# A change to a kernel

A Trainium2 kernel in Tile. Each change is traced through the code before it is run; then its result is given, and at the end why.

## The kernel

This version passes the check below. Parts that the changes do not touch are left out, as marked.

~~~python
import math
from contextlib import ExitStack
import concourse.bass as bass
import concourse.tile as tile
from concourse import mybir
from concourse._compat import with_exitstack
F32 = mybir.dt.float32
BF16 = mybir.dt.bfloat16
U32 = mybir.dt.uint32
I32 = mybir.dt.int32
AF = mybir.ActivationFunctionType
ALU = mybir.AluOpType
AX = mybir.AxisListType
ET = mybir.EngineType
P = 128
# ... lines 16 to 42 stand in the diff
    tc: tile.TileContext,
    x: bass.AP,
    w_lat: bass.AP,
    w_le3: bass.AP,
    expert_w: bass.AP,
    basis: bass.AP,
    golay_t: bass.AP,
    square: bass.AP,
    orders: bass.AP,
    rows: bass.AP,
    out: bass.AP,
):
    nc = tc.nc
    E = x.shape[-1]
    H = E // 2
    NE = expert_w.shape[0]
    L = w_lat.shape[2] - NE
    KC = E // P
    TPT = 4
    BLK = TPT * P
    xf = x.rearrange("b s e -> (b s) e")
    of = out.rearrange("b s e -> (b s) e")
    N = xf.shape[0]
    NT = N // P
    NB = N // BLK
    EPS = 1e-5
# ... lines 69 to 82 stand in the diff
    w_sb = const.tile([P, NE, KC, E], F32, name="w_sb")
    p1 = ExitStack()
    front = p1.enter_context(tc.tile_pool(name="front", bufs=2))
    xin = p1.enter_context(tc.tile_pool(name="xin", bufs=5))
    work = p1.enter_context(tc.tile_pool(name="work", bufs=2))
    sp = p1.enter_context(tc.tile_pool(name="sp", bufs=1))
    small = p1.enter_context(tc.tile_pool(name="small", bufs=3))
    mid = p1.enter_context(tc.tile_pool(name="mid", bufs=1))
    p1c = p1.enter_context(tc.tile_pool(name="p1c", bufs=1))
    cs = p1c.tile([P, X + Q], F32, name="cs")
    cd = p1c.tile([P, X + Q], F32, name="cd")
    cm = p1c.tile([P, 2, X + H], F32, name="cm")
    negb = p1c.tile([P, L], F32, name="negb")
# ... lines 96 to 114 stand in the diff
        nc.sync.dma_start(
            out=xt, in_=xf[b * BLK : (b + 1) * BLK, :].rearrange("(p j) e -> p j e", p=P)
        )
        return xt
    def rsqrt_ops(pool, var, n: int, name: str, to):
# ... lines 120 to 122 left out
        ops = [
            lambda: nc.vector.tensor_scalar(v, var(), EPS, None, ALU.add),
            lambda: nc.vector.tensor_scalar(
                y.bitcast(I32), v.bitcast(I32), -0.5, 1597463007.0, ALU.mult, ALU.add
            ),
        ]
        for i in range(3):
            ops += [
                lambda: nc.vector.tensor_mul(t, y, y),
                lambda: nc.vector.scalar_tensor_tensor(t, t, -0.5, v, ALU.mult, ALU.mult),
# ... lines 133 to 169 left out
    def constants():
        v, g = nc.vector, nc.gpsimd
        ki = sp.tile([P, KC], I32, name="ki")
        g.iota(ki[:, 0:2], pattern=[[2, 2]], base=0, channel_multiplier=4)
        g.iota(ki[:, 2:4], pattern=[[2 * P, 2]], base=1, channel_multiplier=2)
        g.iota(tok, pattern=[[BLK, NB], [1, TPT]], base=0, channel_multiplier=TPT)
        kf = sp.tile([P, KC], F32, name="kf")
        v.tensor_copy(kf, ki)
        kr = sp.tile([P, KC], F32, name="kr")
        v.tensor_scalar(kr, kf, -1.0, float(E), ALU.mult, ALU.add)
        st.ka = sp.tile([P, KC], F32, name="ka")
        v.tensor_tensor(st.ka, kf, kr, ALU.min)
        v.tensor_scalar(st.ka, st.ka, 1.0 / E, 1e-8, ALU.mult, ALU.add)
        st.lx = sp.tile([P, len(scales)], F32, name="lx_sb")
        for i, x_ in enumerate(lx):
# ... lines 185 to 191 stand in the diff
        v.memset(eps, EPS)
        for r in recs:
            v.memset(r, 0.0)
            v.memset(bits_of(r)[:, :, L : L + 1], 1.0)
    def clear_lists():
        nc.gpsimd.memset(zero, 0)
        nl = NPAIR * N // P // 512
        nc.gpsimd.dma_start(
            out=lists.rearrange("(p a n) o -> p a (n o)", p=P, a=nl),
            in_=zero.unsqueeze(1).to_broadcast([P, nl, 512]),
        )
    def setup():
        v = nc.vector
        hst = sp.tile([P, 2, 6], F32, name="hd_st")
        mv = sp.tile([P, 2, 2], F32, name="hd_mv")
        r = sp.tile([P, 2], F32, name="hd_r")
# ... lines 208 to 219 left out
        cnt = sp.tile([P, len(scales)], F32, name="cnt")
# ... lines 221 to 243 left out
        den = n * sum(x_ * x_ for x_ in lx) - sum(lx) ** 2
# ... lines 245 to 263 left out
        ph = sp.tile([P, KC], F32, name="ph")
# ... lines 265 to 277 left out
        for c in range(KC):
            n_ = Q if c < 2 else H
# ... lines 280 to 302 left out
        pw = ps_g.tile([P, 512], F32, name="pg")[:, 0 : KC * L].rearrange(
            "p (c n) -> p c n", n=L
        )
# ... lines 306 to 321 left out
    def setup_code():
        v = nc.vector
        term = sp.tile([96, E], BF16, name="term")
        ops = [
# ... lines 326 to 330 left out
            lambda: v.tensor_scalar(wh[:, 0:H], wl[:, 0:H], 0.5, None, ALU.mult),
# ... lines 332 to 334 left out
        for k in (1, 2):
            ops += [
# ... lines 337 to 342 left out
        ops += [
            lambda: v.tensor_scalar(negb, bel_r, -1.0, None, ALU.mult),
            lambda: v.tensor_copy(ht_b, ht),
            lambda: v.tensor_copy(ident_b, ident),
            lambda: v.tensor_copy(tri_b, tri),
# ... lines 348 to 355 stand in the diff
    NG = NT // GT
    AHEAD_S, AHEAD_L = 11, 17
    PBUFS = AHEAD_S + 1
    PAIRED = NT - 4 * GT
    rounds = [(t, 2 * GT) for t in range(0, PAIRED, 2 * GT)]
    rounds += [(t, GT) for t in range(PAIRED, NT - GT, GT)]
    rounds += [(NT - GT, TPT), (NT - TPT, TPT)]
    xts = {}
    ps_t = p1.enter_context(tc.tile_pool(name="ps_t", bufs=2, space=PSUM))
    ps_g = p1.enter_context(tc.tile_pool(name="ps_g", bufs=2, space=PSUM))
    ps_y = p1.enter_context(tc.tile_pool(name="ps_y", bufs=2, space=PSUM))
    pys = [ps_y.tile([P, 2, 512], F32, name=f"py{i}", bufs=1) for i in range(2)]
# ... lines 368 to 379 stand in the diff
        return rec.bitcast(BF16)[:, :, BITS : BITS + 32]
    groups = [Group() for _ in range(NG)]
    for s in range(NG):
        groups[s].rec = recs[(s // 2) % 3][:, (s % 2) * GT : (s % 2 + 1) * GT, :]
    st = Group()
    ps, pms, pmts, ybs = {}, {}, {}, {}
    def total(g: int):
        k, j = groups[g // GT], g % GT
        if j == 0:
            k.sum = small.tile([P, GT], F32, name="sum")
# ... lines 390 to 392 left out
        ps[g] = front.tile([P, H], F32, name="pp", bufs=PBUFS)
        nc.vector.scalar_tensor_tensor(
            ps[g], xr[:, 0:H], 1.0, xr[:, H:E], ALU.mult, ALU.add,
            accum_out=k.sum[:, j : j + 1],
# ... lines 397 to 406 left out
    def spread(g: int):
        k, j = groups[g // GT], g % GT
        no = small.tile([P, E], BF16, name="no", bufs=2)
        nc.scalar.activation(
            no, xts[g // TPT][:, g % TPT, :], AF.Square, bias=k.sum[:, j : j + 1],
            scale=-float(E), accum_out=k.sq2[:, j : j + 1],
        )
    def scale(s: int):
# ... lines 415 to 442 left out
    def transpose(g: int):
        pm = pms.pop(g)
        pt = ps_t.tile([P, KC, P], F32, name="pt")
        for c in range(KC):
            nc.tensor.transpose(pt[:, c, :], pm[c // 2][:, c % 2 * P : (c % 2 + 1) * P], ident)
        pmts[g] = front.tile([P, KC, P], F32, name="pmt", bufs=2)
        nc.scalar.copy(pmts[g], pt)
# ... lines 450 to 457 left out
        py = pys[g % 2]
# ... lines 459 to 475 left out
    def take_ex(b: int, first: int = 0, past: int = TPT):
# ... lines 477 to 480 left out
        elif a + first == 0:
            k.wide = front.tile([P, 2 * GT, X], F32, name="ex")
# ... lines 483 to 485 left out
    def code(s: int):
# ... lines 487 to 492 left out
        def turn_bits(h):
            if h == 0:
                k.bt = small.tile([L, GT, P], BF16, name="bt", bufs=2)
            pg = ps_g.tile([P, 512], F32, name="pg")[0:L].rearrange("l (j t) -> l j t", t=P)
# ... lines 497 to 501 left out
        def syndrome():
            k.pg = ps_g.tile([P, 512], F32, name="pg")[:, 0 : GT * 12].rearrange(
# ... lines 504 to 535 left out
    def route(n: int):
        t0, S = rounds[n]
        SN = [P, S, NE]
        st = Group()
        def new(name, shape, dt=F32):
            full = [P, {S: 2 * GT}.get(shape[1], shape[1])] + list(shape[2:])
            made = small.tile(full, dt, name=name, bufs=4 if name == "dst" else 1)
            return made[:, 0 : shape[1]]
        def wide(a):
            return a.unsqueeze(2).to_broadcast(SN)
        rv = rev.unsqueeze(1).to_broadcast(SN)
        v = nc.vector
        def begin():
# ... lines 549 to 555 stand in the diff
            v.tensor_tensor(st.pb, st.ex[:, :, L:X], wide(st.mx), ALU.subtract)
            nc.scalar.activation(st.pb, st.pb, AF.Exp)
        def total():
            st.sm = new("sm", [P, S])
            v.tensor_reduce(st.sm, st.pb, AX.X, ALU.add)
        def largest(src, hot):
            def b():
# ... lines 563 to 569 stand in the diff
                v.tensor_tensor(getattr(st, hot), rv, wide(st.at), ALU.is_equal)
            return [b, lambda: v.tensor_mul(st.eq, st.eq, rv), d, e]
        def rest():
            st.pr = new("pr", SN)
            v.scalar_tensor_tensor(
                st.pr, st.hot1, -1e30, st.ex[:, :, L:X], ALU.mult, ALU.add
            )
        def second():
            st.mx = new("m", [P, S])
            v.tensor_reduce(st.mx, st.pr, AX.X, ALU.max)
        final = n + 1 == len(rounds)
        ops = [begin] if final else [begin, shift]
        ops += largest(lambda: st.ex[:, :, L:X], "hot1")
        if final:
            ops += [shift]
        ops += [rest, second] + largest(lambda: st.pr, "hot2")
# ... lines 586 to 604 stand in the diff
        def pair(d, at):
            if d == 1:
                st.oh = new("oh", [P, S, NPAIR], BF16)
            v.tensor_mul(
                st.oh[:, :, at : at + NE - d], st.sel[:, :, 0 : NE - d], st.sel[:, :, d:NE]
            )
        at = 0
        for d in range(1, NE):
            ops.append(lambda d=d, at=at: pair(d, at))
            at += NE - d
        A = S // 4
        def quads():
            st.q4 = small.tile([P, 4, NPAIR], BF16, name="q4", bufs=1)[:, 0:A]
            with nc.allow_low_precision("counts up to 4"):
                v.tensor_reduce(
                    st.q4, st.oh.rearrange("p (a b) k -> p a k b", b=4), AX.X, ALU.add
                )
        def rank():
            pr = ps_g.tile([P, 512], F32, name="pg")[:, 0 : S * NPAIR]
            pr = st.pk = pr.rearrange("p (s k) -> p s k", k=NPAIR)
# ... lines 625 to 652 left out
        def place():
            st.pl = new("pl", [P, S, NPAIR])
            v.tensor_mul(st.pl, st.pk, st.oh)
        def where():
            st.dst = new("dst", [P, S], I32)
            with nc.allow_low_precision("whole numbers"):
                v.tensor_reduce(st.dst, st.pl, AX.X, ALU.add)
        def scatter(j):
            dma = nc.gpsimd.indirect_dma_start(
                out=lists,
                out_offset=bass.IndirectOffsetOnAxis(ap=st.dst[:, j : j + 1], axis=0),
                in_=tok[:, t0 + j : t0 + j + 1],
                in_offset=None,
                bounds_check=NPAIR * N - 1,
                oob_is_err=False,
            )
            tc.declare_no_dep(dma.ins, group="lists", reason="rows of their own")
            tc.add_to_no_dep_group("lists", dma.ins)
# ... lines 671 to 680 stand in the diff
        ranks += [more, lambda: v.tensor_add(cum, cum, st.mo)]
        if final:
            return ops + [None, rank, quads] + ranks + [None] + chances + weights
        ops += [quads, None, rank] + chances + weights
        ops += [lambda: put_records(t0, S)] if t0 + GT < NT else []
        return ops + ranks
    def load_expert(e: int):
# ... lines 688 to 764 stand in the diff
            done = 0
            while routes and done < n:
                op = routes.pop(0)
                if op is None:
                    return
                op()
                done += 1
        def throw(n):
            for _ in range(min(n, len(scatters))):
                scatters.pop(0)()
        def steps(ops, n):
            for _ in range(min(n, len(ops))):
                ops.pop(0)()
# ... lines 778 to 786 stand in the diff
        totals, spreads = list(range(GT, NT)), list(range(GT, NT))
        for g in range(-2, NT):
            if (g + AHEAD_L) % TPT == 0 and 4 <= (g + AHEAD_L) // TPT < NB:
                xts[(g + AHEAD_L) // TPT] = load_block((g + AHEAD_L) // TPT)
            if g == 2:
# ... lines 792 to 796 left out
            if g == NT - 1:
                take_ex(NB - 1, 0, TPT - 1)
            if g + 2 < NT:
                fold(g + 2)
            level()
            steps(scales, 1)
# ... lines 803 to 814 left out
            if g % GT == 1 and g > 1:
                now = code(g // GT - 1)
# ... lines 817 to 821 left out
            if now:
                now.pop(0)()
            if g < PAIRED:
                push(4)
            elif g < NT - TPT:
                push(7)
            else:
                for _ in range(3):
# ... lines 830 to 832 left out
        bits, turn_a, turn_b, syndrome, correct = last
        assert not routes and not scales
        routes += route(len(rounds) - 1)
        push(99)
        push(99)
# ... lines 838 to 875 stand in the diff
            out_offset=None,
            in_=src,
            in_offset=bass.IndirectOffsetOnAxis(ap=idx, axis=0),
# ... lines 879 to 996 stand in the diff
            in_=k.x,
            in_offset=None,
            bounds_check=N - 1,
            oob_is_err=False,
# ... lines 1001 to 1065 stand in the diff
    L0_attn_b_el,
    L0_attn_W_le,
    L0_attn_b_le,
    L0_ffn_router_w,
    L0_ffn_expert_weights,
):
    import numpy as np
    import concourse.bacc as bacc
    from concourse.bass_utils import run_bass_kernel_spmd
    E = L0_attn_x.shape[-1]
    N = L0_attn_x.shape[0] * L0_attn_x.shape[1]
    NE = L0_ffn_expert_weights.shape[0]
    k = np.arange(E)
    turn = 2.0 * np.pi * ((k[:, None] * k[None, :]) % E) / E
    basis = ((np.cos(turn) + np.sin(turn)) / np.sqrt(E)).astype(np.float32)
    basis = np.concatenate([basis[k::n, : E // 2] for k, n in ((0, 4), (2, 4), (1, 2))])
# ... lines 1082 to 1085 left out
    golay_t = np.zeros((24, 12), np.float32)
    golay_t[:12] = [[float(v) for v in r] for r in words]
    golay_t[12:] = np.eye(12)
    square = np.stack([np.eye(P), np.triu(np.ones((P, P)), 1)], axis=1).astype(np.float32)
    w_lat = np.concatenate([np.asarray(L0_attn_W_el), np.asarray(L0_ffn_router_w).T], axis=1)
    w_lat = w_lat.reshape(E // P, P, -1).transpose(1, 0, 2)
# ... lines 1092 to 1116 stand in the diff
        "w_lat": w_lat,
        "w_le3": w_le3.reshape(96, E),
        "expert_w": L0_ffn_expert_weights,
        "basis": basis,
        "golay_t": golay_t,
        "square": square,
        "orders": orders,
        "rows": rows.astype(np.float32),
    }
    arrays = {f"in_{n}": np.ascontiguousarray(a) for n, a in arrays.items()}
    nc = bacc.Bacc("TRN2", target_bir_lowering=False, num_devices=1)
    args = [
        nc.dram_tensor(n, a.shape, mybir.dt.from_np(a.dtype), kind="ExternalInput").ap()
        for n, a in arrays.items()
    ]
    out = nc.dram_tensor("out", L0_attn_x.shape, F32, kind="ExternalOutput").ap()
# ... lines 1133 to 1136 left out
~~~

## The check

Each version is built for the chip and then run in the instruction-level simulator with its race detector on. The run must end, and the outputs must be finite and agree with the reference within bounds. A version can fail by a data race, a semaphore race, a deadlock, NaN or inf, wrong values, a read of memory that it has not written, or a refusal by the build. The simulator fills memory that was never written with NaN and refuses most reads of bytes that still belong to an earlier tile. Tile gives a tile its slot at its first write; tiles of one tag take their slots in the order in which the code first writes them, while other ready work may be reordered; a deadlock over slots is found when the kernel is built. The race detector takes semaphore waits and drains, with what follows from them, as order. Queue order serves between TensorE's matmuls and transposes, except in the row-tile case below; on another engine it does not order a compute instruction's write after an earlier compute instruction's read, whatever the distance. It also counts as data races, when nothing orders them, two engines on one PSUM bank and 32-partition quadrant, reads included; two matmuls from different row tiles of one tiling mode into one bank and quadrant; and two Pool instructions in which different Q7 cores both read or both write the same 16 partitions, the cores being counted from each operand's start partition. A wait on an engine's compute instruction covers its earlier compute instructions. Most reads of SBUF or PSUM bytes last written under another tensor's name are refused, padding included.

## Change 1, to the kernel above

~~~diff
--- before.py
+++ after.py
@@ -16,27 +16,11 @@
 PSUM = bass.MemoryType.PSUM
 DRAM = bass.MemoryType.DRAM
 NPAIR = 28
-RING = 16
 META = 28
 BITS = 24
 IN_RANGE = "worked out on the chip from counts that add up to the number of tokens"
-def pair_path(ne=8):
-    pairs = [(a, b) for a in range(ne) for b in range(a + 1, ne)]
-    path, used = [(0, 1)], {(0, 1)}
-    def go():
-        if len(path) == len(pairs):
-            return True
-        for p in pairs:
-            if p not in used and set(p) & set(path[-1]):
-                path.append(p)
-                used.add(p)
-                if go():
-                    return True
-                path.pop()
-                used.discard(p)
-        return False
-    assert go()
-    return path
+def pairs_of(ne=8):
+    return [(a, a + d) for d in range(1, ne) for a in range(ne - d)]
 @with_exitstack
 def kernel_body(
     ctx: ExitStack,
@@ -69,14 +53,16 @@
     X = L + NE
     Q = E // 4
     WY = X + H
-    NI = 2 * NT + NPAIR - 1
-    NIP = (NI + 3) // 4 * 4
+    NREST = NPAIR - 1
+    NPURE = NT - NREST
+    NITEM = 2 * NREST + NE - 1
     const = ctx.enter_context(tc.tile_pool(name="const", bufs=1))
     bt = ctx.enter_context(tc.tile_pool(name="bt", bufs=1))
     dram = ctx.enter_context(tc.tile_pool(name="dram", bufs=1, space=DRAM))
     lists = dram.tile([NPAIR * N, 1], I32, name="lists")
     recd = dram.tile([N, META], F32, name="recd")
     yd = dram.tile([N, E], F32, name="yd")
+    ed = dram.tile([NITEM * P, E], F32, name="ed")
     ident = const.tile([P, P], F32, name="ident")
     ident_b = const.tile([P, P], BF16, name="ident_b")
     wle3 = const.tile([96, E], BF16, name="wle3")
@@ -96,19 +82,24 @@
     tri = p1c.tile([P, P], F32, name="tri")
     tri_b = p1c.tile([P, P], BF16, name="tri_b")
     ones_b = p1c.tile([P, P], BF16, name="ones_b")
+    ones_f = p1c.tile([1, P], F32, name="ones_f")
     iota_e = p1c.tile([P, NE], F32, name="iota_e")
     cum = p1c.tile([P, NPAIR], BF16, name="cum")
     tok = p1c.tile([P, NT], I32, name="tok")
     eps = p1c.tile([P, 1], F32, name="eps")
-    ord_sb = p1c.tile([NPAIR, 3 * NPAIR], F32, name="ord_sb")
+    NR = 6 * NPAIR + 2 * NPAIR
+    ord_sb = p1c.tile([NPAIR, orders.shape[1]], F32, name="ord_sb")
+    upto_o = ord_sb[:, 0:NPAIR]
+    uptoid_o = ord_sb[:, 0 : 2 * NPAIR]
+    at = 2 * NPAIR
+    len_o = ord_sb[:, at : at + 2 * NE]
+    at += 2 * NE
+    rows_o = ord_sb[:, at : at + 4 * NR].rearrange("p (a n) -> p a n", a=4)
     row_sb = p1c.tile([P, rows.shape[0]], F32, name="row_sb")
     base_r = row_sb[:, 0:NPAIR]
-    dbase_r = row_sb[:, NPAIR : 2 * NPAIR]
-    mem_r = row_sb[:, 2 * NPAIR : (2 + NE) * NPAIR].rearrange("p (e k) -> p e k", e=NE)
-    at = (2 + NE) * NPAIR
-    cnt_r = row_sb[:, at : at + 512]
-    upto_r = row_sb[:, at + 512 : at + 512 + NE * NE].rearrange("p (a b) -> p a b", a=NE)
-    bel_r = row_sb[:, at + 512 + NE * NE :]
+    steplo_r = row_sb[:, NPAIR : 2 * NPAIR]
+    stephi_r = row_sb[:, 2 * NPAIR : 3 * NPAIR]
+    bel_r = row_sb[:, 3 * NPAIR :]
     ht_b = p1c.tile([L, 12], BF16, name="ht_b")
     def load_block(b: int):
         xt = xin.tile([P, TPT, E], F32, name="xt")
@@ -185,7 +176,8 @@
             v.memset(st.lx[:, i : i + 1], x_)
         v.memset(ones_b, 1.0)
         v.memset(cum, 0.0)
-        v.memset(wring, 0.0)
+        v.memset(ones_f, 1.0)
+        nc.gpsimd.memset(ioff, 0)
         for e in range(NE):
             v.memset(iota_e[:, e : e + 1], float(e))
         v.tensor_scalar(rev, iota_e, -1.0, float(NE), ALU.mult, ALU.add)
@@ -348,8 +340,6 @@
             lambda: v.tensor_copy(base_b, base_r[0:1, :]),
             lambda: v.tensor_copy(tf, ti),
             lambda: v.tensor_copy(qf, qi),
-            lambda: v.tensor_scalar(vi, vi, 16 * RING - 1, None, ALU.bitwise_and),
-            lambda: v.tensor_scalar(ve, vi, -NONE, None, ALU.add),
         ]
         return ops
     GT = 2 * TPT
@@ -368,12 +358,9 @@
     recs = [p1c.tile([P, 2 * GT, META], F32, name=f"rec{i}") for i in range(3)]
     rev = p1c.tile([P, NE], F32, name="rev")
     base_b = p1c.tile([1, NPAIR], BF16, name="base_b")
-    ti = mid.tile([P, 2], I32, name="ti")
-    tf = mid.tile([P, 2], F32, name="tf")
-    qi = mid.tile([P, NT], I32, name="qi")
-    vi = mid.tile([P, NE], I32, name="vi")
-    ve = mid.tile([P, NE], BF16, name="ve")
-    NONE = 16.0 * ((NT - 1) % RING) + NE
+    ti = mid.tile([P, 1], I32, name="ti")
+    tf = mid.tile([P, 1], F32, name="tf")
+    qi = mid.tile([P, NITEM], I32, name="qi")
     class Group:
         pass
     def bits_of(rec):
@@ -549,7 +536,7 @@
             s, j = t0 // GT, t0 % GT
             st.ex = (groups[s].wide if t0 < PAIRED else groups[s].ex)[:, j : j + S]
             st.rec = recs[(t0 // (2 * GT)) % 3][:, t0 % (2 * GT) : t0 % (2 * GT) + S, :]
-            st.mx = new("mx", [P, S])
+            st.mx = st.m1 = new("mx", [P, S])
             v.tensor_reduce(st.mx, st.ex[:, :, L:X], AX.X, ALU.max)
         def shift():
             st.pb = new("pb", SN)
@@ -563,7 +550,8 @@
                 st.eq = new("eq", SN)
                 v.tensor_tensor(st.eq, src(), wide(st.mx), ALU.is_equal)
             def d():
-                st.at = new("at", [P, S])
+                st.at = new("at" + hot, [P, S])
+                setattr(st, "at" + hot, st.at)
                 v.tensor_reduce(st.at, st.eq, AX.X, ALU.max)
             def e():
                 setattr(st, hot, new(hot, SN))
@@ -586,19 +574,19 @@
         def chosen():
             st.sel = new("sel", SN, BF16)
             v.tensor_add(st.sel, st.hot1, st.hot2)
-        def probs():
-            st.sp = new("sp", SN)
-            v.tensor_mul(st.sp, st.pb, st.sel)
-        def norm_of():
+        def behind():
+            st.p2 = new("p2", [P, S])
+            v.tensor_tensor(st.p2, st.mx, st.m1, ALU.subtract)
+            nc.scalar.activation(st.p2, st.p2, AF.Exp)
+        def den_of():
             st.den = new("den", [P, S])
-            v.tensor_reduce(st.den, st.sp, AX.X, ALU.add)
-        ops += [chosen]
+            v.tensor_add(st.den, st.sm, st.p2)
+        ops += [chosen, behind]
         chances = [
             total,
             lambda: v.reciprocal(st.sm, st.sm),
-            lambda: v.tensor_mul(st.pb, st.pb, wide(st.sm)),
-            probs,
-            norm_of,
+            lambda: v.tensor_mul(st.p2, st.p2, st.sm),
+            den_of,
             lambda: v.tensor_scalar(st.den, st.den, 1e-6, None, ALU.add),
             lambda: v.reciprocal(st.den, st.den),
         ]
@@ -671,10 +659,26 @@
         def more():
             st.mo = small.tile([P, NPAIR], F32, name="mo", bufs=1)
             v.tensor_reduce(st.mo, st.q4.rearrange("p a k -> p k a"), AX.X, ALU.add)
+        def weigh():
+            st.w1 = new("w1", [P, S])
+            v.tensor_mul(st.w1, st.sm, st.den)
+            st.w2 = new("w2", [P, S])
+            v.tensor_mul(st.w2, st.p2, st.den)
+        def biases():
+            v.tensor_mul(st.sm, st.sm, st.w1)
+            v.tensor_mul(st.p2, st.p2, st.w2)
+        def swap():
+            st.lo = new("lo", [P, S])
+            v.tensor_tensor(st.lo, st.athot1, st.athot2, ALU.is_gt)
+            v.tensor_sub(st.den, st.w1, st.w2)
         weights = [
-            lambda: v.tensor_mul(st.rec[:, :, 0:NE], st.sp, wide(st.den)),
-            lambda: v.tensor_mul(st.sp, st.sp, st.rec[:, :, 0:NE]),
-            lambda: v.tensor_reduce(st.rec[:, :, 9], st.sp, AX.X, ALU.add),
+            weigh,
+            biases,
+            lambda: v.tensor_add(st.rec[:, :, 9], st.sm, st.p2),
+            swap,
+            lambda: v.tensor_mul(st.lo, st.lo, st.den),
+            lambda: v.tensor_add(st.rec[:, :, 0], st.w2, st.lo),
+            lambda: v.tensor_sub(st.rec[:, :, 1], st.w1, st.lo),
         ]
         ranks = [None, place, where]
         ranks += [lambda: scatters.extend(lambda j=j: scatter(j) for j in range(S))]
@@ -688,77 +692,126 @@
         nc.sync.dma_start(
             out=w_sb[:, e, :, :], in_=expert_w[e].rearrange("(c p) o -> p c o", p=P)
         )
-    G = 16
-    addrs = {}
-    qf = bt.tile([P, NT], F32, name="qf")
-    begin = bt.tile([P, NPAIR], F32, name="begin")
-    step = bt.tile([P, NPAIR], F32, name="step")
-    woff = bt.tile([1, NIP], I32, name="woff")
-    slot = bt.tile([1, NIP], I32, name="slot")
-    wcol = bt.tile([1, NIP], I32, name="wcol")
-    wring = bt.tile([P, RING * 16], F32, name="wring")
+    qf = bt.tile([P, NITEM], F32, name="qf")
+    toks = bt.tile([P, NPURE], I32, name="toks")
+    woff = bt.tile([1, 2 * P], I32, name="woff")
+    ioff = bt.tile([1, 64], I32, name="ioff")
+    row_r = bt.tile([P, NR], F32, name="row_r")
+    adr_i = bt.tile([P, NITEM], I32, name="adr_i")
+    adr_r = bt.tile([P, 3, NREST], I32, name="adr_r")
     md = Group()
-    def bounds_a():
+    MAGIC = 12582912.0
+    def floors(to, src, shift):
+        nc.vector.tensor_scalar(to, src, shift, 1.0 / P, ALU.add, ALU.mult)
+        nc.vector.tensor_scalar(to, to, MAGIC, -MAGIC, ALU.add, ALU.add)
+    def whole_a():
         pc = ps_g.tile([P, 512], F32, name="pg")[0:NPAIR, 0:P]
         nc.tensor.matmul(pc, cum, ones_b, start=True, stop=True)
+        md.full = mid.tile([NPAIR, P], F32, name="full")
+        floors(md.full, pc, 0.5 - P / 2)
         md.cnt = mid.tile([NPAIR, P], F32, name="cntk")
         nc.vector.tensor_copy(md.cnt, pc)
-    def bounds_b():
-        po = ps_g.tile([P, 512], F32, name="pg")[:, 0 : 3 * NPAIR]
-        nc.tensor.matmul(po, md.cnt, ord_sb, start=True, stop=True)
-        nc.vector.tensor_copy(begin, po[:, 0:NPAIR])
-        md.off = mid.tile([P, 2 * NPAIR], F32, name="off")
-        nc.vector.tensor_copy(md.off, po[:, NPAIR:])
-        nc.vector.tensor_sub(step, dbase_r, md.off[:, NPAIR:])
-    def place_q(t: int, room):
-        cmp = room[:, 0 : G * NPAIR].rearrange("p (g k) -> p g k", k=NPAIR)
-        jump = room[:, G * NPAIR : G * (NPAIR + 1)]
+    def whole_b():
+        po = ps_g.tile([P, 512], F32, name="pg")[:, 0 : 2 * NPAIR]
+        nc.tensor.matmul(po, md.full, uptoid_o, start=True, stop=True)
+        f = mid.tile([P, NPAIR], F32, name="upto_f")
+        nc.vector.tensor_copy(f, po[:, 0:NPAIR])
+        step = mid.tile([P, NPAIR], F32, name="step")
+        nc.vector.tensor_scalar(step, po[:, NPAIR:], -1.0, float(NT), ALU.mult, ALU.add)
+        scr = mid.tile([P, NPAIR], F32, name="scr")
+        at = mid.tile([P, 3], F32, name="at3")
+        for i, st_ in enumerate((step, steplo_r, stephi_r)):
+            nc.vector.scalar_tensor_tensor(
+                scr, f, tf, st_, ALU.is_le, ALU.mult, accum_out=at[:, i : i + 1]
+            )
+        idx = mid.tile([P, 1], I32, name="idx")
+        nc.vector.tensor_add(idx, at[:, 0:1], tf)
+        md.tt = mid.tile([P, P], I32, name="tt")
+        nc.gpsimd.indirect_dma_start(
+            out=md.tt[0:NPURE, :],
+            out_offset=None,
+            in_=lists.rearrange("(r c) o -> r (c o)", c=P),
+            in_offset=bass.IndirectOffsetOnAxis(ap=idx[0:NPURE, :], axis=0),
+            bounds_check=NPAIR * N // P - 1,
+            oob_is_err=False,
+        )
+        pi = ps_g.tile([P, 512], F32, name="pg")[0:1, 0 : 2 * P]
+        for h in range(2):
+            nc.tensor.matmul(
+                pi[:, h * P : (h + 1) * P], at[:, 1 + h : 2 + h], ident, start=True, stop=True
+            )
+        for h in range(2):
+            nc.vector.tensor_scalar(
+                woff[:, h * P : (h + 1) * P], pi[:, h * P : (h + 1) * P], float(h), None, ALU.add
+            )
+    def whole_c():
+        tf_ = mid.tile([P, P], F32, name="ttf")
+        nc.vector.tensor_copy(tf_[0:NPURE, :], md.tt[0:NPURE, :])
+        pt = ps_g.tile([P, 512], F32, name="pg")[:, 0:NPURE]
+        nc.tensor.transpose(pt, tf_[0:NPURE, :], ident[0:NPURE, 0:NPURE])
+        nc.vector.tensor_copy(toks, pt)
+    def rest_a():
+        ph = ps_g.tile([P, 512], F32, name="pg")[0:NPAIR, 0:P]
+        nc.tensor.matmul(ph, upto_o, md.full, start=True, stop=True)
+        md.h = mid.tile([NPAIR, P], F32, name="h")
+        nc.vector.tensor_scalar(md.h, ph, float(NPURE), None, ALU.min)
+    def rest_b():
+        pl = ps_g.tile([P, 512], F32, name="pg")[0:NE, 0:P]
+        nc.tensor.matmul(pl, len_o[:, 0:NE], md.cnt, start=True, stop=False)
+        nc.tensor.matmul(pl, len_o[:, NE:], md.h, start=False, stop=True)
+        md.c = mid.tile([NE, P], F32, name="c")
+        floors(md.c, pl, P / 2 - 0.5)
+    def rest_c():
+        pr = ps_g.tile([P, 512], F32, name="pg")[:, 0:NR]
+        nc.tensor.matmul(pr, md.cnt, rows_o[:, 0, :], start=True, stop=False)
+        nc.tensor.matmul(pr, md.h, rows_o[:, 1, :], start=False, stop=False)
+        nc.tensor.matmul(pr, md.c, rows_o[0:NE, 2, :], start=False, stop=False)
+        nc.tensor.matmul(pr, ones_f, rows_o[0:1, 3, :], start=False, stop=True)
+        nc.vector.tensor_copy(row_r, pr)
+    SEG = NE * (NE - 1)
+    first_r = row_r[:, 0:NPAIR]
+    first_i = row_r[:, 4 * NPAIR : 4 * NPAIR + SEG]
+    step_i = row_r[:, 4 * NPAIR + SEG :]
+    GI = 8
+    def item_adr(j: int, room):
+        n = min(GI, NITEM - j)
+        cmp = room[:, 0 : n * SEG].rearrange("p (g k) -> p g k", k=SEG)
+        jump = room[:, GI * SEG : GI * SEG + n]
         nc.vector.tensor_tensor(
             cmp,
-            qf[:, t : t + G].unsqueeze(2).to_broadcast([P, G, NPAIR]),
-            begin.unsqueeze(1).to_broadcast([P, G, NPAIR]),
+            qf[:, j : j + n].unsqueeze(2).to_broadcast([P, n, SEG]),
+            first_i.unsqueeze(1).to_broadcast([P, n, SEG]),
             ALU.is_ge,
         )
-        nc.vector.tensor_mul(cmp, cmp, step.unsqueeze(1).to_broadcast([P, G, NPAIR]))
+        nc.vector.tensor_mul(cmp, cmp, step_i.unsqueeze(1).to_broadcast([P, n, SEG]))
         nc.vector.tensor_reduce(jump, cmp, AX.X, ALU.add)
-        addrs[t // G] = bt.tile([P, G], I32, name="addr", bufs=2)
-        nc.vector.tensor_add(addrs[t // G], jump, qf[:, t : t + G])
-    def takes_a():
-        end = md.off[:, 0:NPAIR]
-        lo = mid.tile([P, NPAIR], F32, name="lo")
-        nc.vector.tensor_scalar(lo, begin, tf[:, 0:1], None, ALU.max)
-        hi = mid.tile([P, NPAIR], F32, name="hi")
-        nc.vector.tensor_scalar(hi, end, tf[:, 1:2], None, ALU.min)
-        nc.vector.tensor_tensor(lo, lo, hi, ALU.is_lt)
-        use = mid.tile([P, NE, NPAIR], F32, name="use")
-        nc.vector.tensor_mul(use, mem_r, lo.unsqueeze(1).to_broadcast([P, NE, NPAIR]))
-        md.takes = mid.tile([P, NE], F32, name="takes")
-        nc.vector.tensor_reduce(md.takes, use, AX.X, ALU.max)
-        takes_b = mid.tile([P, NE], BF16, name="takes_b")
-        nc.vector.tensor_copy(takes_b, md.takes)
-        md.pn = ps_g.tile([P, 512], F32, name="pg")[:, 0:NE]
-        nc.tensor.matmul(md.pn, tri_b, takes_b, start=True, stop=True)
-    def takes_b():
-        first = mid.tile([P, 1], F32, name="first")
-        nc.vector.tensor_reduce(first, md.pn, AX.X, ALU.add)
-        md.num = mid.tile([P, NE], F32, name="num")
-        run = mid.tile([P, NE, NE], F32, name="run")
-        nc.vector.tensor_mul(
-            run, upto_r, md.takes.unsqueeze(1).to_broadcast([P, NE, NE])
-        )
-        nc.vector.tensor_reduce(md.num, run, AX.X, ALU.add)
-        nc.vector.scalar_tensor_tensor(
-            md.num, md.num, first, md.takes, ALU.add, ALU.mult
-        )
-        md.pi = ps_g.tile([P, 512], F32, name="pg")[0:1, 0:NIP]
-    def takes_c(e: int):
-        hot = mid.tile([P, NIP], BF16, name="hot", bufs=3)
-        nc.vector.tensor_scalar(hot, cnt_r[:, 0:NIP], md.num[:, e : e + 1], None, ALU.is_equal)
-        nc.tensor.matmul(md.pi, ve[:, e : e + 1], hot, start=(e == 0), stop=(e == NE - 1))
-    def takes_d():
-        nc.vector.tensor_scalar(wcol, md.pi, NONE, None, ALU.add)
-        nc.vector.tensor_scalar(woff, wcol, NE - 1, None, ALU.bitwise_and)
-        nc.vector.tensor_scalar(slot, wcol, 4, None, ALU.logical_shift_right)
+        nc.vector.tensor_add(adr_i[:, j : j + n], jump, qf[:, j : j + n])
+    def item_experts(room):
+        cmp = room[0:1, 0 : NITEM * (NE - 1)].rearrange("p (g k) -> p g k", k=NE - 1)
+        starts = first_i.rearrange("p (e k) -> p e k", e=NE)[0:1, 1:, 0]
+        nc.vector.tensor_tensor(
+            cmp,
+            qf[0:1, :].unsqueeze(2).to_broadcast([1, NITEM, NE - 1]),
+            starts.unsqueeze(1).to_broadcast([1, NITEM, NE - 1]),
+            ALU.is_ge,
+        )
+        with nc.allow_low_precision("whole numbers"):
+            nc.vector.tensor_reduce(ioff[:, 0:NITEM], cmp, AX.X, ALU.add)
+    def rest_adr(i: int, room, first, past):
+        n = past - first
+        cmp = room[:, 0 : n * NPAIR].rearrange("p (g k) -> p g k", k=NPAIR)
+        jump = room[:, GI * SEG : GI * SEG + n]
+        q = qf[:, first:past]
+        nc.vector.tensor_tensor(
+            cmp,
+            q.unsqueeze(2).to_broadcast([P, n, NPAIR]),
+            first_r.unsqueeze(1).to_broadcast([P, n, NPAIR]),
+            ALU.is_ge,
+        )
+        step = row_r[:, (1 + i) * NPAIR : (2 + i) * NPAIR]
+        nc.vector.tensor_mul(cmp, cmp, step.unsqueeze(1).to_broadcast([P, n, NPAIR]))
+        nc.vector.tensor_reduce(jump, cmp, AX.X, ALU.add)
+        nc.vector.tensor_add(adr_r[:, i, first:past], jump, q)
     def pass_1():
         now, routes, scales = [], [], []
         def push(n):
@@ -778,9 +831,8 @@
         loads()
         nc.scalar.preload_act_table_set("natural_log_exp_and_others")
         constants()
-        nc.gpsimd.iota(ti, pattern=[[P, 2]], base=0, channel_multiplier=P)
-        nc.gpsimd.iota(vi, pattern=[[1, NE]], base=0, channel_multiplier=16)
-        nc.gpsimd.iota(qi, pattern=[[P, NT]], base=0, channel_multiplier=1)
+        nc.gpsimd.iota(ti, pattern=[[0, 1]], base=0, channel_multiplier=1)
+        nc.gpsimd.iota(qi, pattern=[[P, NITEM]], base=0, channel_multiplier=1)
         setup()
         rest = setup_code()
         scales += scale(0)
@@ -838,38 +890,33 @@
         bits()
         push(99)
         throw(99)
-        bounds_a()
+        whole_a()
         turn_a()
-        bounds_b()
+        whole_b()
         turn_b()
-        place_q(0, mid.tile([P, E], F32, name="cmp"))
         syndrome()
+        rest_a()
         correct()
         push(99)
         put_records(NT - GT, GT)
         assert not routes and not scatters
-        takes_a()
-        takes_b()
-        for e in range(NE):
-            takes_c(e)
-        takes_d()
+        whole_c()
+        rest_b()
+        rest_c()
     with tc.manual_schedule():
         pass_1()
     p1.close()
-    mp = ctx.enter_context(tc.tile_pool(name="mp", bufs=27))
-    xnp = ctx.enter_context(tc.tile_pool(name="xnp", bufs=3))
-    xgp = ctx.enter_context(tc.tile_pool(name="xgp", bufs=22))
-    w2 = ctx.enter_context(tc.tile_pool(name="w2", bufs=2))
-    rings = ctx.enter_context(tc.tile_pool(name="rings", bufs=1))
+    AHEAD_K, AHEAD_X, AHEAD_Y, AHEAD_N, AHEAD_T = 7, 5, 2, 3, 2
+    mp = ctx.enter_context(tc.tile_pool(name="mp", bufs=16))
+    xgp = ctx.enter_context(tc.tile_pool(name="xgp", bufs=12))
+    w2 = ctx.enter_context(tc.tile_pool(name="w2", bufs=3))
     ps_x = ctx.enter_context(tc.tile_pool(name="ps_x", bufs=2, space=PSUM))
     ps_e = ctx.enter_context(tc.tile_pool(name="ps_e", bufs=5, space=PSUM))
     ps_c = ctx.enter_context(tc.tile_pool(name="ps_c", bufs=1, space=PSUM))
-    xring = rings.tile([P, RING, KC * P], F32, name="xring")
-    aring = rings.tile([P, RING, E], F32, name="aring")
-    mix = rings.tile([P, E], F32, name="mix")
+    room = w2.tile([P, GI * SEG + 32], F32, name="room", bufs=1)
     class Tile:
-        pass
-    tiles = {}
+        def __init__(self, kind: str, n: int):
+            self.kind, self.n = kind, n
     def gather(dst, src, idx, limit):
         nc.gpsimd.indirect_dma_start(
             out=dst,
@@ -879,118 +926,129 @@
             bounds_check=limit - 1,
             oob_is_err=False,
         )
-    def fetch_tok(t: int):
-        k = tiles[t] = Tile()
+    def fetch_tok(k):
+        if k.kind == "whole":
+            k.tok = toks[:, k.n : k.n + 1]
+            return
         k.tok = mp.tile([P, 1], I32, name="tok2")
-        at = addrs[t // G][:, t % G : t % G + 1]
-        if t >= AHEAD_R:
-            now = w2.tile([P, 1], I32, name="at", bufs=4)
-            nc.vector.tensor_copy(now, at)
-            at = now
-        gather(k.tok, lists, at, NPAIR * N)
-    def fetch_x(t: int):
-        k = tiles[t]
+        adr = adr_i if k.kind == "item" else adr_r[:, 0, :]
+        gather(k.tok, lists, adr[:, k.n : k.n + 1], NPAIR * N)
+    def fetch_x(k):
         k.x = xgp.tile([P, E], F32, name="xg")
         gather(k.x, xf, k.tok, N)
-        k.rec = mp.tile([P, META], F32, name="rec", bufs=22)
+        k.rec = mp.tile([P, META], F32, name="rec")
         gather(k.rec, recd, k.tok, N)
-    def fetch_y(t: int):
-        k = tiles[t]
-        k.y = w2.tile([P, E], F32, name="yg", bufs=3)
+    def fetch_y(k):
+        if k.kind == "item":
+            return
+        k.y = w2.tile([P, E], F32, name="yg", bufs=4)
         gather(k.y, yd, k.tok, N)
-    def normalize(t: int):
-        k = tiles[t]
-        k.xn = xnp.tile([P, E], F32, name="xn2")
+        if k.kind == "rest":
+            k.parts = []
+            for h in range(2):
+                part = w2.tile([P, E], F32, name=f"part{h}", bufs=2)
+                gather(part, ed, adr_r[:, 1 + h, k.n : k.n + 1], NITEM * P)
+                k.parts.append(part)
+    def normalize(k):
+        if k.kind == "rest":
+            return
+        k.xn = w2.tile([P, E], F32, name="xn2", bufs=3)
         nc.vector.tensor_scalar(
             k.xn, k.x, k.rec[:, 10:11], k.rec[:, 11:12], ALU.subtract, ALU.mult
         )
-    def turn(t: int):
-        k = tiles[t]
-        k.pt = ps_x.tile([P, KC * P], F32, name="pt2")
+    def turn(k):
+        if k.kind == "rest":
+            return
+        pt = ps_x.tile([P, KC * P], F32, name="pt2")
         for c in range(KC):
-            nc.tensor.transpose(
-                k.pt[:, c * P : (c + 1) * P], k.xn[:, c * P : (c + 1) * P], ident
-            )
-    def enter(t: int):
-        nc.scalar.copy(xring[:, t % RING, :], tiles[t].pt)
-    def open_tile(t: int):
-        k = tiles[t]
-        s = t % RING
-        nc.vector.tensor_copy(wring[:, s * 16 : s * 16 + NE], k.rec[:, 0:NE])
-        nc.vector.memset(aring[:, s, :], 0.0)
+            nc.tensor.transpose(pt[:, c * P : (c + 1) * P], k.xn[:, c * P : (c + 1) * P], ident)
+        k.xt = w2.tile([P, KC, P], F32, name="xt2", bufs=4)
+        nc.scalar.copy(k.xt.rearrange("p c t -> p (c t)"), pt)
     regs = {}
-    def load_regs(i: int):
-        for key, src, eng, top in (
-            ("w", woff, ET.PE, NE - 1),
-            ("a", slot, ET.Activation, RING - 1),
-            ("d", slot, ET.DVE, RING - 1),
-            ("c", wcol, ET.DVE, RING * 16 - 1),
-        ):
-            _, vals = nc.values_load_multi_w_load_instructions(
-                src[0:1, i : i + 4],
-                engines=(eng,),
-                min_val=0,
-                max_val=top,
-                skip_runtime_bounds_check_because=IN_RANGE,
-            )
-            for n in range(4):
-                regs[key, i + n] = vals[n]
-    xws = {}
-    def take(i: int):
-        xw = w2.tile([P, KC, P], F32, name="xw", bufs=TAKES + 1)
-        nc.scalar.copy(
-            xw.rearrange("p c t -> p (c t)").unsqueeze(1),
-            xring[:, bass.ds(regs.pop(("a", i)), 1), :],
-        )
-        xws[i] = xw
-    def product(i: int):
-        xw = xws.pop(i)
+    def load_regs(src, i: int):
+        _, vals = nc.values_load_multi_w_load_instructions(
+            src[0:1, i : i + 4],
+            engines=(ET.PE,),
+            min_val=0,
+            max_val=NE - 1,
+            skip_runtime_bounds_check_because=IN_RANGE,
+        )
+        for n in range(4):
+            regs[src is woff, i + n] = vals[n]
+    def expert(k, h: int):
+        src, i = (woff, h * P + k.n) if k.kind == "whole" else (ioff, k.n)
+        if (src is woff, i) not in regs:
+            load_regs(src, i)
+        return regs.pop((src is woff, i))
+    def product(k, h: int):
         pe = ps_e.tile([P, E], F32, name="pe")
-        e = regs.pop(("w", i))
+        e = expert(k, h)
         for c in range(KC):
             nc.tensor.matmul(
                 pe.unsqueeze(1),
-                xw[:, c, :],
+                k.xt[:, c, :],
                 w_sb[:, bass.ds(e, 1), c, :],
                 start=(c == 0),
                 stop=(c == KC - 1),
             )
-        acc = aring[:, bass.ds(regs.pop(("d", i)), 1), :]
-        nc.vector.scalar_tensor_tensor(
-            acc, pe.unsqueeze(1), wring[:, bass.ds(regs.pop(("c", i)), 1)], acc,
-            ALU.mult, ALU.add,
-        )
-    def gate(t: int):
-        acc = aring[:, t % RING, :]
-        nc.scalar.activation(acc, acc, AF.Silu, bias=tiles[t].rec[:, 9:10])
-    def triple(t: int):
-        k = tiles[t]
+        return pe
+    def triple(k):
+        if k.kind == "item":
+            return
         k.b3 = w2.tile([P, 3, 32], BF16, name="b3", bufs=3)
         bits = k.rec.bitcast(BF16)[:, BITS : BITS + 32]
         nc.vector.tensor_copy(k.b3, bits.unsqueeze(1).to_broadcast([P, 3, 32]))
-    def turn_code(t: int):
-        k = tiles[t]
+    def turn_code(k):
+        if k.kind == "item":
+            return
         pc = ps_c.tile([96, P], F32, name="pc")
         nc.tensor.matmul(
             pc, k.b3.rearrange("p k l -> p (k l)"), ident_b, start=True, stop=True
         )
-        k.ct = w2.tile([96, P], BF16, name="ct")
+        k.ct = w2.tile([96, P], BF16, name="ct", bufs=2)
         nc.scalar.copy(k.ct, pc)
-    def mend(t: int):
-        k = tiles[t]
+    def mend(k):
         pw = ps_e.tile([P, E], F32, name="pe")
         nc.tensor.matmul(pw, k.ct, wle3, start=True, stop=True)
         nc.vector.tensor_add(k.y, pw, k.y)
-    def combine(t: int):
-        k = tiles[t]
-        nc.vector.tensor_add(mix[:, 0:Q], k.y[:, 0:Q], k.y[:, Q:H])
-        nc.vector.tensor_sub(mix[:, Q:H], k.y[:, 0:Q], k.y[:, Q:H])
-        nc.vector.tensor_sub(mix[:, H:E], mix[:, 0:H], k.y[:, H:E])
-        nc.vector.tensor_add(mix[:, 0:H], mix[:, 0:H], k.y[:, H:E])
-        nc.vector.tensor_mul(mix, mix, aring[:, t % RING, :])
-        nc.vector.tensor_add(k.x, mix, k.x)
-    def put(t: int):
-        k = tiles.pop(t)
+        k.mix = w2.tile([P, E], F32, name="mix", bufs=2)
+        nc.vector.tensor_add(k.mix[:, 0:Q], k.y[:, 0:Q], k.y[:, Q:H])
+        nc.vector.tensor_sub(k.mix[:, Q:H], k.y[:, 0:Q], k.y[:, Q:H])
+        nc.vector.tensor_sub(k.mix[:, H:E], k.mix[:, 0:H], k.y[:, H:E])
+        nc.vector.tensor_add(k.mix[:, 0:H], k.mix[:, 0:H], k.y[:, H:E])
+    def scaled(out, src, k):
+        nc.scalar.activation(out, src, AF.Copy, scale=k.rec[:, 0:1])
+    def added(k, src):
+        nc.vector.scalar_tensor_tensor(k.acc, src, k.rec[:, 1:2], k.acc, ALU.mult, ALU.add)
+        nc.scalar.activation(k.acc, k.acc, AF.Silu, bias=k.rec[:, 9:10])
+    def work_on(k, beside):
+        if k.kind == "item":
+            pe = product(k, 0)
+            beside()
+            res = w2.tile([P, E], F32, name="res", bufs=3)
+            nc.scalar.copy(res, pe)
+            nc.sync.dma_start(out=ed[k.n * P : (k.n + 1) * P, :], in_=res)
+            return
+        k.acc = w2.tile([P, E], F32, name="acc", bufs=3)
+        if k.kind == "whole":
+            pe = product(k, 0)
+            scaled(k.acc, pe, k)
+            beside()
+            mend(k)
+            added(k, product(k, 1))
+        else:
+            beside()
+            mend(k)
+            scaled(k.acc, k.parts[0], k)
+            added(k, k.parts[1])
+    def combine(k):
+        if k.kind == "item":
+            return
+        nc.vector.tensor_mul(k.mix, k.mix, k.acc)
+        nc.vector.tensor_add(k.x, k.mix, k.x)
+    def put(k):
+        if k.kind == "item":
+            return
         dma = nc.gpsimd.indirect_dma_start(
             out=of,
             out_offset=bass.IndirectOffsetOnAxis(ap=k.tok, axis=0),
@@ -1001,65 +1059,50 @@
         )
         tc.declare_no_dep(dma.ins, group="rows", reason="rows of their own")
         tc.add_to_no_dep_group("rows", dma.ins)
-    LAST = NPAIR // 2
-    AHEAD_R, AHEAD_X, AHEAD_N, AHEAD_T, TAKES = 8, 6, 4, 2, 4
-    CODE = 1
+    LEAD, PAUSE = 12, 6
+    TAIL = 2 * NREST
+    kinds = ["whole"] * LEAD
+    among = NPURE - LEAD - PAUSE - TAIL
+    for j in range(NITEM):
+        kinds += ["item"]
+        kinds += ["whole"] * ((j + 1) * among // NITEM - j * among // NITEM)
+    kinds += ["whole"] * PAUSE + ["rest", "whole", "whole"] * NREST
+    seen = {}
+    tiles = []
+    for kind in kinds:
+        tiles.append(Tile(kind, seen.get(kind, 0)))
+        seen[kind] = tiles[-1].n + 1
+    assert seen == {"whole": NPURE, "item": NITEM, "rest": NREST}
+    half = NREST // 2
+    side = [lambda: item_adr(0, room), lambda: item_experts(room)]
+    side += [lambda j=j: item_adr(j, room) for j in range(GI, NITEM, GI)]
+    side += [
+        lambda i=i, a=a, b=b: rest_adr(i, room, a, b)
+        for i in range(3)
+        for a, b in ((0, half), (half, NREST))
+    ]
+    NTILE = len(tiles)
+    def each(n, op):
+        if 0 <= n < NTILE:
+            op(tiles[n])
     with tc.manual_schedule():
-        for t in range(AHEAD_R):
-            fetch_tok(t)
-            if 1 <= t <= AHEAD_X:
-                fetch_x(t - 1)
-        load_regs(0)
-        for t in range(AHEAD_T):
-            normalize(t)
-            turn(t)
-            enter(t)
-            for i in (0, 1) if t == 0 else range(2, TAKES):
-                take(i)
-            if t == 0:
-                open_tile(0)
-        for t in range(AHEAD_T, AHEAD_N):
-            normalize(t)
-        for i in range(NI + 2 * LAST):
-            t = i // 2
-            f = t - LAST
-            if i % (2 * G) == G // 2 and t // G * G + G < NT:
-                place_q(t // G * G + G, mix)
-            if i % 4 == 0 and i + 4 < NIP:
-                load_regs(i + 4)
-            if i % 2 == 0:
-                if 0 <= f - 1 < NT:
-                    put(f - 1)
-                if t + AHEAD_R < NT:
-                    fetch_tok(t + AHEAD_R)
-                if t + AHEAD_X < NT:
-                    fetch_x(t + AHEAD_X)
-                if 0 <= f + 2 < NT:
-                    fetch_y(f + 2)
-                if t + AHEAD_N < NT:
-                    normalize(t + AHEAD_N)
-                if 0 < t and t + AHEAD_T < NT:
-                    turn(t + AHEAD_T)
-            elif t + 1 < NT:
-                open_tile(t + 1)
-            if i % 2 == 0 and 0 < t and t + AHEAD_T < NT:
-                enter(t + AHEAD_T)
-            if 0 < i and i + TAKES < NI:
-                take(i + TAKES)
-            if i < NI:
-                product(i)
-            if i == 0:
-                turn(AHEAD_T)
-                enter(AHEAD_T)
-                take(TAKES)
-            if i % 2 == 0 and 0 <= f + CODE < NT:
-                turn_code(f + CODE)
-            if i % 2 == 1 and 0 <= f + CODE + 2 < NT:
-                triple(f + CODE + 2)
-            if i % 2 == 1 and 0 <= f < NT:
-                mend(f)
-                gate(f)
-                combine(f)
+        for n in range(-AHEAD_K, NTILE + 2):
+            each(n + AHEAD_K, fetch_tok)
+            each(n + AHEAD_X, fetch_x)
+            each(n + AHEAD_Y, fetch_y)
+            each(n - 1, combine)
+            each(n - 1, put)
+            each(n + AHEAD_N, normalize)
+            each(n + 2, triple)
+            def beside():
+                each(n + AHEAD_T, turn)
+                each(n + 1, turn_code)
+            if 0 <= n < NTILE:
+                work_on(tiles[n], beside)
+            else:
+                beside()
+            if n >= 0 and side:
+                side.pop(0)()
 def kernel(
     L0_attn_x,
     L0_attn_W_el,
@@ -1092,25 +1135,46 @@
     w_le3 = np.zeros((3, 32, E), np.float32)
     w_le3[:, :24] = np.asarray(L0_attn_W_le)
     w_le3[:, 24] = np.asarray(L0_attn_b_le)
-    pairs = [(a, a + d) for d in range(1, NE) for a in range(NE - d)]
-    path = pair_path(NE)
-    rank = [path.index(p) for p in pairs]
-    before = np.array([[float(rj < rk) for rk in rank] for rj in rank])
-    upto = np.array([[float(rj <= rk) for rk in rank] for rj in rank])
-    prev = np.array([[float(rj == rk - 1) for rk in rank] for rj in rank])
-    orders = np.concatenate([before, upto, prev], axis=1).astype(np.float32)
+    pairs = pairs_of(NE)
+    dims = 2 * NPAIR + NE + 1
+    unit = np.eye(dims)
+    n_, h_, c_, one = unit[:NPAIR], unit[NPAIR : 2 * NPAIR], unit[2 * NPAIR : -1], unit[-1]
+    whole = [h_[k] - (h_[k - 1] if k else 0.0) for k in range(NPAIR)]
+    left = [n_[k] - P * whole[k] for k in range(NPAIR)]
+    row_at = [k * float(N) * one + P * whole[k] for k in range(NPAIR)]
+    first = [sum(left[:k], 0.0 * one) for k in range(NPAIR)]
+    segs = [
+        [pairs.index(tuple(sorted((e, (e + i) % NE)))) for i in range(1, NE)] for e in range(NE)
+    ]
+    starts = [
+        P * sum(c_[:e], 0.0 * one) + sum([left[k] for k in segs[e][:i]], 0.0 * one)
+        for e in range(NE)
+        for i in range(NE - 1)
+    ]
+    flat = [k for s in segs for k in s]
+    def of_pair(k, e):
+        return starts[e * (NE - 1) + segs[e].index(k)]
+    def steps(a):
+        return [a[i] - (a[i - 1] if i else 0.0) for i in range(len(a))]
+    cols = list(first)
+    cols += steps([row_at[k] - first[k] for k in range(NPAIR)])
+    cols += steps([of_pair(k, pairs[k][0]) - first[k] for k in range(NPAIR)])
+    cols += steps([of_pair(k, pairs[k][1]) - first[k] for k in range(NPAIR)])
+    cols += starts
+    cols += steps([row_at[k] - s for k, s in zip(flat, starts)])
+    cols = np.stack(cols, axis=1)
+    lens = np.stack([sum(left[k] for k in segs[e]) for e in range(NE)], axis=1)
+    upto = np.triu(np.ones((NPAIR, NPAIR)))
+    tall = np.zeros((4, NPAIR, cols.shape[1]))
+    tall[0], tall[1] = cols[:NPAIR], cols[NPAIR : 2 * NPAIR]
+    tall[2, :NE], tall[3, 0] = cols[2 * NPAIR : -1], cols[-1]
+    orders = np.concatenate(
+        [upto, np.eye(NPAIR), lens[:NPAIR], lens[NPAIR : 2 * NPAIR], *tall], axis=1
+    ).astype(np.float32)
     base = np.arange(NPAIR) * float(N)
-    dbase = base - np.array([base[rank.index(r - 1)] if r else 0.0 for r in rank])
-    mem = np.array([[float(e in p) for p in pairs] for e in range(NE)])
+    ends = np.array(pairs + [pairs[-1]], dtype=np.float64)
     rows = np.concatenate(
-        [
-            base,
-            dbase,
-            mem.reshape(-1),
-            1.0 + np.arange(512),
-            np.tril(np.ones((NE, NE))).reshape(-1),
-            np.asarray(L0_attn_b_el),
-        ]
+        [base, *(ends[1:] - ends[:-1]).T, np.asarray(L0_attn_b_el)]
     )
     arrays = {
         "x": L0_attn_x,
~~~

### Trace

1. The diff, hunk by hunk.
- Header: `RING` goes; `pairs_of` replaces `pair_path`.
- Sizes: `NREST` = 27, `NPURE` = NT − 27, `NITEM` = 61; new DRAM tile `ed`.
- `p1c`: new `ones_f`; `ord_sb` widens, `NR` = 224; `row_sb` is re-cut.
- `constants`: memsets of `ones_f` and `ioff`; `wring` goes.
- `setup_code`, `mid`: `vi`, `ve` go; `ti`, `tf` become [P, 1]; `qi` becomes [P, 61].
- `route`: `m1`, tags `athot1`, `athot2`, `p2`, `w1`, `w2`, `lo`; record columns 0, 1, 9.
- `bt`: `toks`, `woff`, `ioff`, `row_r`, `adr_i`, `adr_r`; `whole_a` to `rest_c` on tag `pg`; `item_adr`, `item_experts`, `rest_adr` on `room`.
- End of pass 1: new call order.
- Pass 2: new pools, three tile kinds, new loop.
- Host: new `orders`, `rows`.

2. Sizes. `among = NPURE - LEAD - PAUSE - TAIL` = NT − 99, and `tt[0:NPURE]` needs NT − 27 ≤ 128. The input shape is not printed. The passing `clear_lists` needs 28·NT divisible by 512, so NT is a multiple of 128; with NT = 128, NPURE = 101, `among` = 29, and whole tiles number 12 + 29 + 6 + 54 = 101. E = 512 from KC = 4. `SEG` = 56, and 112 + 56 + 56 = 224 = NR.

3. Route values. `pb` of the top expert is exp(0) = 1, so its probability is 1/sm; `p2` = exp(m2 − m1)/sm. `behind` runs after `second`, so `st.mx` is the tag `m` tile and `m1` the tag `mx` tile: both stay live. `at` = 8 − e, so `athot1 > athot2` means the top expert is the lower one: column 0 = w2 + (w1 − w2) = w1, column 1 = w2. `weigh` precedes `biases`, and `den` is reused only after both. The values match the old ones.

4. Are there enough whole tiles? Σ floor(n_k/128) ≥ NT − 27, because 28 remainders below 128 that sum to a multiple of 128 give at most 27·128. `floors` computes (n − 63.5)/128, whose fraction lies within ±0.496, so rounding gives the floor; with +63.5 it gives the ceiling. For whole tile t in pair k, `idx` = t + Σ_{j<k}(NT − full_j) = k·NT + (t − F_{k−1}), a full row of list k. t ≤ 100 < F_27 keeps k ≤ 27. `woff` = accumulated steps from (0, 1), with `+h` supplying the 1. Partitions 101 to 127 are finite and unused.

5. Legality in `whole_*` and `rest_*`. Each DVE op has at most one PSUM input, and all start at partition 0. The two `pi` matmuls both start in one bank, but neither accumulates, and the Trainium skill, "PSUM — Partial Sum Buffer", states that a start clears bits and not data. `rest_c` chains K = 28, 28, 8, 1, all from partition 0, so one row tile. `whole_c` writes `tf_[0:101]` and reads only that; `pt` is [128, 101]. Each `pg` tile of these functions is read out inside its own function, so none of them holds a slot across calls.

6. Leftover indices. After capping `h` at 101, Σ left = N − 101·128 = 27·128 exactly, so every rest position is a real token. Each token sits in two expert segments, Σ len = 54·128; Σ ceil ≤ 54 + 7 = 61 = NITEM by the argument of step 4. So `adr_r[:, 1 + h]` stays under 61·128 rows of `ed`.

7. Padding positions of items. A position past an expert's last segment continues in that segment's list beyond n_k. `clear_lists` zeroed `lists`, so it yields token 0 or a token of the next list: valid for `xf` and `recd`. Can the address leave `lists`, so that the gather skips and `tok2` stays unwritten? Expert 7's last segment is pair (6, 7), index 6, and trailing items add at most 7·128 + 127 rows past its count. Pair index 27 is (0, 7), last segment of no expert (expert 0 ends with (0, 7): i = 7 gives (0, 7), index 27). That corrects the clause before it: expert 0 pads in list 27 by under 128 rows past n_27, which is out of range only if n_27 > N − 128, nearly all tokens on one pair. `ioff` counts starts ≤ q, at most 7.

8. `load_regs` ranges. Loads come at i = 0, 4, …; whole h = 0 reads `woff[100:104]`, h = 1 reads up to 232 of 256, all written in `whole_b`. Items read `ioff[60:64]`; columns 61 to 63 come from `nc.gpsimd.memset(ioff, 0)`. At most 12 PE values are live, two to three groups of four; the Trainium skill does not say how many registers there are.

9. Trace order of address writes. `side` pops one entry per n from 0: `item_adr(0)` at 0, `item_experts` at 1, j = 8 at 2, … j = 56 at 8, `rest_adr` at 9 to 14. First item is tile 12, fetched at n = 5; item 8 is tile 12 + 8 + 3 = 23, fetched at 16. The last item is tile 100 or 101, stored at n ≤ 101; first rest is tile 108, its `ed` gather is traced at n = 106 and its token at 101. All 61 items write `ed` before the first read, and `ed` is a pool tile outside any no-dep group. `room` is 480 wide: `cmp` takes at most 448 (items), 427 (experts), 14·28 = 392 (rest); `jump` ends at 462.

10. Slot lifetimes in pass 2, each against trace order.
- `tok2`: only item and rest tiles take one; rest tiles hold it from n+7 to `put` at n−1, at most 3 live of 16.
- `xg`: n+5 to n−1, 7 of 12; `rec` 6 of 16.
- `yg`: written for n+2, last read in `mend(n)`, 3 of 4.
- `part`: rest tiles are 3 apart, 1 live of 2.
- `xn2`: n+3 written, n+2 turned afterwards, 2 of 3. `xt2`: n to n+2, 3 of 4.
- `b3`: 2 of 3. `ct`: `ct(n+1)` written in `beside`, `ct(n)` read by `mend` after it; `ct(n−1)` was freed one trip before, 2 of 2.
- `mix`, `acc`: written at n after `combine(n−1)`.
- `pe`: each is read before the next product. PSUM: 2 + 5 + 1 = 8 banks.
No write needs a slot whose release is traced later.

11. Space in pass 2, KiB per partition. `w_sb` 64; `xg` 24; `yg` 8, parts 8, `xn2` 6, `xt2` 8, `mix` 4, `res` 6, `acc` 6, `room` 2: about 136 plus small tiles, with 64 KiB of rings removed. In pass 1 `ord_sb` grows to 968·4 = 3,872 bytes and `bt` by about 3 KiB; `row_sb` loses 772 − 56 columns, about 2.8 KiB, and `mid` loses `cmp`, `use` and `hot`. The net change is small; the total cannot be formed from printed lines.

12. Rest tiles. `scaled` and `added` use column 0 with the pair's lower expert part and column 1 with the higher, matching `of_pair(k, pairs[k][0])` and `[1]`. Each token is in one whole or rest tile, so the `rows` scatters are disjoint. `md.tt` gathers `lists` after `throw(99)`; the gather itself is not declared no-dep. The lines loading `ord_sb` and `row_sb` are left out. `tf` and `qf` are copied in `setup_code`, whose ops are consumed in lines left out.

13. Weighing. No printed line gives a certain fault. The riskiest new access is the gather of `ed` through `adr_r`; it is closed by the static stores `ed[k.n * P : (k.n + 1) * P, :]` for all 61 items, traced five trips earlier, and by the bound of step 6. Residual risks are a builder refusal on the int32 outputs or pass 1 space. The forecast is a pass.

Verdict before the run: it passes the check (chance of passing: 66 in 100).

### Result

The version passed the check. It also gave the right result on a Trainium2 chip.

## Why change 1 passed

A near version read memory that it had not written, or went out of bounds:

~~~text
RuntimeError: Attempt to read data for sbuf tensor ioff_131 (id: 38) accessed memory that's partially uninitialized
~~~

From that version to this one:

~~~diff
--- before.py
+++ after.py
@@ -178,4 +178,5 @@
         v.memset(cum, 0.0)
         v.memset(ones_f, 1.0)
+        nc.gpsimd.memset(ioff, 0)
         for e in range(NE):
             v.memset(iota_e[:, e : e + 1], float(e))
@@ -700,5 +701,5 @@
     adr_r = bt.tile([P, 3, NREST], I32, name="adr_r")
     md = Group()
-    MAGIC = 8388608.0
+    MAGIC = 12582912.0
     def floors(to, src, shift):
         nc.vector.tensor_scalar(to, src, shift, 1.0 / P, ALU.add, ALU.mult)
~~~

The tightest spot is the register load for item tiles. `load_regs` always reads `src[0:1, i : i + 4]`, and `expert` calls it at i = 0, 4, …, 60. `item_experts` writes only `ioff[:, 0:NITEM]`, and `NITEM` = 2·27 + 8 − 1 = 61, so it covers columns 0 to 60. The load for item 60 reads `ioff[60:64]`, and nothing in pass 2 writes columns 61 to 63. `nc.gpsimd.memset(ioff, 0)` in `constants` writes all 64 columns under the name `ioff` long before that load. The three extra values are loaded but never popped.

The near version lacks that memset, and its message names the tensor: `ioff_131`, "partially uninitialized". The message names no instruction; the last group-of-four load is the only printed read of `ioff` that reaches unwritten columns, since every earlier load stays within columns 0 to 59. The other differing line, `MAGIC`, changes the values that `floors` gives, not which columns of `ioff` are written or read. The deciding rule is the check's: a register load of SBUF bytes never written is refused, whether or not the value is used. The column ranges come from the code. On a chip those three registers would go unused, so harm from them is unlikely (not run).

`woff` needs no such cover: `whole_b` writes all 256 columns, and with NPURE = 101 the highest load reads 228 to 231.

The trace in hindsight. The forecast was right. Step 8 decided it: it found the load `ioff[60:64]` and the memset that covers columns 61 to 63. Step 9 is loose in "The last item is tile 100 or 101": item 60 is tile 12 + 60 + ⌊60·29/61⌋ = 100, stored at n = 100, six trips before the gather at n = 106, so step 13's "five trips earlier" is six. Step 11 is false in two sizes: `row_sb` loses 856 − 84 = 772 columns, about 3.0 KiB, and `bt` does not grow by 3 KiB but shrinks from about 5.2 KiB to 3.3 KiB, since `begin`, `step`, `slot`, `wcol`, `wring` and `addr` go. Step 7's clause that pair 27 is the last segment of no expert is false, as the step itself corrects. Step 2 inferred NT = 128 and E = 512 without printed shapes; steps 11 and 12 rested on left-out lines. The pass settles the doubts on int32 outputs, PE registers and pass 1 space.

To carry over. When a change loads registers in fixed groups from a table whose filled length is not a multiple of the group, check who writes the tail columns under that tile's name before the last load.
